# A change to a kernel

A Trainium2 kernel in raw Bass for eight cores. Each change is traced through the code before it is run; then its result is given, and at the end why.

## The inputs

From the reference program:

~~~python
kernel_name = 'mk_hybrid_d1_jaxref_r8_ac3e63'
~~~

The reference program's inputs, by name, type and shape, before any split over the cores:

~~~text
L0_attn_a_x: float32 [16, 512, 128]
L0_attn_a_qkv_w: float32 [128, 384]
L0_attn_a_qkv_b: float32 [384]
L0_attn_a_out_w: float32 [128, 128]
L0_attn_a_out_b: float32 [128]
L0_attn_b_qkv_w: float32 [128, 384]
L0_attn_b_qkv_b: float32 [384]
L0_attn_b_out_w: float32 [128, 128]
L0_attn_b_out_b: float32 [128]
L0_ffn_ln_gamma: float32 [128]
L0_ffn_ln_beta: float32 [128]
L0_ffn_fc1_q: int32 [128, 512]
L0_ffn_fc1_scales: float32 [1, 512]
L0_ffn_fc1_bias: float32 [512]
L0_ffn_fc2_q: int32 [512, 128]
L0_ffn_fc2_scales: float32 [4, 128]
L0_ffn_fc2_bias: float32 [128]
~~~

## The kernel

This version passes the check below.

~~~python
from contextlib import ExitStack
import concourse.bass as bass
from concourse import mybir
from concourse.alu_op_type import AluOpType as ALU
F32 = mybir.dt.float32
BF16 = mybir.dt.bfloat16
I32 = mybir.dt.int32
ACT = mybir.ActivationFunctionType
AX_X = mybir.AxisListType.X
P = 128
CORES = 8
BATCH, TOK, D = 16, 512, 128
SEQS = BATCH // CORES
HEADS, HD = 16, 8
ROT = HD // 2
FF = 512
LAYERS = 2
ITEMS = LAYERS * SEQS
HALVES = 2 * ITEMS
R = TOK // P
HR = R // 2
HT = TOK // 2
FC = FF // P
GROUPS = 4 * HALVES
STEPS = 4 * GROUPS
TERMS = 8
MAX_TERM = TERMS - 1
MAX_PARTS = 4
MAX_ROWS = 4 * MAX_PARTS
VCOLS = 32
VROW = HEADS * VCOLS + VCOLS
SCALE = HD ** -0.5
EPS = 1e-5
PAIRS_SWAPPED = [p ^ ROT for p in range(32)]
VEC_RING, ACT_RING, PBUF = 3, 4, 4
ROPE_ON_VECTOR = (0,)
SUM_ON_VECTOR = (0, 1)
SPLIT_ON_VECTOR = (0, 1)
LOADS = ((0, 2), (2, 4), (4, 8))
PICKED = (0, 2)
PICKS = LOADS[0][1]
WARM_UP = (11, 47)
WARM_STEPS = 11
PART_DMAS = 5
LAG, GAP = 8, 8
MAX_T, O_T = 3.6, 2.85
PV_T = 1.75
V_FIRST = 3.2
BEFORE = {"ln_stat": -1, "ln_in": 1, "x_t": 1.5, "qk": 3.5, "swap": 5.5, "rope": 5.5, "rope_sum": 6.55,
          "split_hi": 9.5, "split_rest": 9.6, "first_parts": 7.7, "split_mid": 10.5, "split_lo": 12.1,
          "other_parts": 12, "stack": 13, "v": 4.5}
BY_ITEM = ("first_parts", "other_parts", "stack")
SECOND_SEQUENCE = (4, 14)
BEHIND = {"x_biased": -6, "attn_t": 2.5, "out": 4, "ln_post": 5.5, "h_t": 8.5, "fc1": 10.5, "fc1_b": 11.5,
          "silu": 11.5, "silu_b": 12.6, "x2_base": 13.5, "fc2": 13.5, "next": 17.5}
SOON = (1, 3)
BEHIND_SOON = {"x_biased": -6, "attn_t": 2, "out": 3, "ln_post": 4, "h_t": 6.5, "fc1": 7.5, "fc1_b": 8.7, "silu": 9.5,
               "silu_b": 10.5, "x2_base": 7, "fc2": 11.5, "next": 12.5}
BEFORE_SOON = {"ln_stat": -0.9, "ln_in": 0.9, "x_t": 3, "qk": 4.2, "swap": 5, "rope": 6.2, "rope_sum": 6.25,
               "split_hi": 9, "split_rest": 9.6, "first_parts": 7.5, "split_mid": 10.6, "split_lo": 11.1,
               "other_parts": 11.5, "stack": 12.5, "v": 10}
def max_step(m):
    return m + (GAP if m >= STEPS // 2 else 0)
def exp_step(e):
    return max_step(e) + LAG
def schedule():
    jobs = []
    def at(time, kind, *index):
        jobs.append((time, len(jobs), (kind,) + index))
    def before(time, kind, u):
        if kind not in BY_ITEM:
            at(time, kind, u)
        elif u % 2:
            at(time, kind, u // 2)
    def gather(time, item):
        for pair in range(PICKS if item in PICKED else 0):
            for side in (1, 0):
                at(time + pair, "pick", item, pair, side)
    at(-50, "warm_up", 0)
    for n, kind in enumerate(BEFORE):
        for u in range(2):
            before(n - 40 if kind != "v" else V_FIRST + u, kind, u)
        if kind == "x_t":
            at(n - 40, "pick_tables")
        if kind == "qk":
            at(n - 40, "warm_up", 1)
    at(-2, "prepare")
    for m in range(WARM_STEPS):
        at(max_step(m) + 0.32, "spin", "before", 2)
    at(max_step(STEPS // 2) + 0.25, "spin", "beside", 10)
    for m in range(STEPS // 2 + 2, STEPS // 2 + GAP):
        at(max_step(m) + 0.32, "spin", "between", 2)
    last = exp_step(STEPS - 1)
    for dt in (0, 1):
        at(last + dt, "spin", "beside", 4)
    for dt, n in ((0.05, 4), (BEHIND_SOON["attn_t"] + 0.15, 3), (BEHIND_SOON["ln_post"] + 2.45, 6),
                  (BEHIND_SOON["h_t"] + 0.15, 2), (BEHIND_SOON["silu"] + 0.05, 2), (BEHIND_SOON["silu_b"] + 0.05, 6)):
        at(last + O_T + dt, "spin", "after", n)
    gather(-0.1, 0)
    for m in range(STEPS):
        at(max_step(m) + 0.3, "max", m)
        at(exp_step(m), "exp", m)
        at(exp_step(m | 1) + PV_T, "pv", m)
    for n in range(GROUPS):
        last = 4 * n + 3
        at(max_step(last) + 0.35, "split_max", n)
        at(max_step(last) + MAX_T, "max_t", n)
        if n % 2:
            at(exp_step(last) + PV_T + 0.05, "o_copy", n // 2)
            at(exp_step(last) + O_T, "o_t", n // 2)
    starts = {2 + n: SECOND_SEQUENCE[n] for n in range(2)}
    for u in range(HALVES):
        t = exp_step(16 * u + 15) + O_T
        behind = BEHIND_SOON if u in SOON else BEHIND
        for kind, dt in behind.items():
            if kind in ("fc1", "silu"):
                at(t + dt + 0.1, kind, u, 0)
            elif kind in ("fc1_b", "silu_b"):
                at(t + dt + 0.1, kind[:-2], u, 1)
            elif kind == "fc2" and u == HALVES - 2:
                at(exp_step(STEPS - 1) + O_T + BEHIND["out"] + 0.2, kind, u)
            elif kind != "next":
                at(t + dt + 0.1, kind, u)
        if u + 4 < HALVES:
            starts[u + 4] = t + behind["next"]
        else:
            at(t + BEHIND["next"] + 10, "store", u)
    for u, t in starts.items():
        for kind, dt in (BEFORE_SOON if u - 4 in SOON else BEFORE).items():
            before(t + dt + 0.1, kind, u)
            if kind == "other_parts" and u % 2:
                gather(t + dt + 0.2, u // 2)
    return [job for _, _, job in sorted(jobs)]
JOBS = schedule()
def places(uses):
    return {use: n for n, use in enumerate(use for job in JOBS for use in uses(job))}
VEC = places(lambda job: [job + (0,), job + (1,)] if job[0] == "max" else
             [job] if job[0] in ("v", "o_t", "out", "fc2") or job[0] == "pick" and job[3] == 0 else [])
ACTQ = places(lambda job: [job + (0,), job + (1,)] if job[0] == "exp" else
              [job] if job[0] in ("x_t", "qk", "max_t", "attn_t", "h_t", "fc1") or job[0] == "pick" and job[3] == 1 else [])
def term_slots(side, n):
    return slice(n, MAX_TERM, 3) if side else slice(3 * n, min(3 * n + 3, MAX_TERM))
def half_of(u):
    item, h = divmod(u, 2)
    return item, item % SEQS, item // SEQS, h
def spread(ap, n):
    return ap.unsqueeze(1).broadcast_to([ap.shape[0], n, ap.shape[1]])
def hybrid_layers(nc, x, w_attn, b_qk, b_v, b_out, gamma, beta, fc1_q, fc1_s, fc1_b, fc2_q, fc2_s, fc2_b,
                  cos_t, sin_t, ident_t, max_row_t, out):
    with ExitStack() as ctx:
        def sb(name, shape, dt=F32):
            return ctx.enter_context(nc.sbuf_tensor(name, shape, dt))
        def ps(name, shape, dt=F32):
            return ctx.enter_context(nc.psum_tensor(name, shape, dt))
        def sem(name):
            return ctx.enter_context(nc.semaphore(name))
        qk_dram = nc.dram_tensor("qk_dram", (2, P, TERMS, TOK), BF16, kind="Internal").ap()
        ident = sb("ident", [P, P])
        ident_bf = sb("ident_bf", [P, P], BF16)
        picker = sb("picker", [P, 2, 3, PICKS, P // TERMS, TERMS], BF16)
        max_row = sb("max_row", [P, 1])
        cos_sb = sb("cos_sb", [P, TOK])
        sin_sb = sb("sin_sb", [P, TOK])
        w_sb = sb("w_sb", [P, LAYERS, 4, D])
        qk_bias = sb("qk_bias", [P, LAYERS, 2])
        v_bias = sb("v_bias", [P, LAYERS, D])
        out_bias = sb("out_bias", [P, LAYERS, D])
        gamma_sb = sb("gamma_sb", [P, 1])
        beta_sb = sb("beta_sb", [P, 1])
        q1_int = sb("q1_int", [P, FF], I32)
        q2_int = sb("q2_int", [P, FC, D], I32)
        s1 = sb("s1", [P, FF])
        s2 = sb("s2", [P, FC, D])
        w1 = sb("w1", [P, FF])
        w2 = sb("w2", [P, FC, D])
        fc1_bias = sb("fc1_bias", [P, FC])
        fc2_bias = sb("fc2_bias", [P, D])
        fc2_bias_half = sb("fc2_bias_half", [P, D])
        neg_half = sb("neg_half", [P, HR])
        fill = sb("fill", [P, 2, HT], BF16)
        x_all = sb("x_all", [P, SEQS, R, D])
        stats_in = sb("stats_in", [P, 2, HR, 6])
        mv_in = sb("mv_in", [P, 2, HR, 2])
        var_in = sb("var_in", [P, 2, HR])
        rstd_in = sb("rstd_in", [P, 2, HR])
        xn = sb("xn", [P, 2, HR, D])
        xnT = sb("xnT", [P, 2, TOK])
        lin = sb("lin", [P, 2, 2, HT])
        swapped = sb("swapped", [P, 2, 2, HT])
        rope_a = sb("rope_a", [P, 2, 2, HT])
        rope_b = sb("rope_b", [P, 2, 2, HT])
        rotated = sb("rotated", [P, 2, 2, HT])
        rest = sb("rest", [P, 2, 2, HT])
        parts = sb("parts", [P, 2, 3, TOK], BF16)
        qk_stack = [sb(f"qk_stack{i}", [P, 2, HEADS // 2, TOK], BF16) for i in range(2)]
        q_stack, k_stack = [[stack[:, side] for stack in qk_stack] for side in range(2)]
        v_sb = [sb(f"v_sb{i}", [P, R, VROW]) for i in range(2)]
        neg_max = sb("neg_max", [P, 2, HR, 2, 2])
        max_parts = sb("max_parts", [P, 2, HR, 2, MAX_PARTS, 2], BF16)
        max_rest = sb("max_rest", [P, HR, 2, 2])
        max_rows = sb("max_rows", [MAX_ROWS, 2, HT], BF16)
        probs = sb("probs", [P, PBUF, 2, 2, HT])
        o_sb = sb("o_sb", [P, 2, HT])
        l_inv = sb("l_inv", [P, 2, HR, 8])
        attn = sb("attn", [P, 2, HR, D])
        attnT = sb("attnT", [P, 2, HT])
        x_biased = sb("x_biased", [P, 2, HR, D])
        x1 = sb("x1", [P, 2, HR, D])
        stats_post = sb("stats_post", [P, 2, HR, 6])
        mv_post = sb("mv_post", [P, 2, HR, 2])
        var_post = sb("var_post", [P, 2, 2, HR])
        rstd_post = sb("rstd_post", [P, 2, 2, HR])
        hn = sb("hn", [P, 2, HR, D])
        h0 = sb("h0", [P, HR, D])
        x1_h0 = sb("x1_h0", [P, HR, D])
        x2_base = sb("x2_base", [P, 2, HR, D])
        hT = sb("hT", [P, 2, HT])
        fc1_y = sb("fc1_y", [P, FC, HT])
        fc1_t = sb("fc1_t", [P, FC, HT])
        act_sb = sb("act_sb", [P, 2, FC, HT])
        vec_bank = [ps(f"vec_bank{i}", [P, TOK]) for i in range(VEC_RING)]
        act_bank = [ps(f"act_bank{i}", [P, TOK]) for i in range(ACT_RING)]
        o_bank = ps("o_bank", [P, TOK])
        ident_loaded = sem("ident_loaded")
        x_loaded = [sem(f"x_loaded{i}") for i in range(SEQS)]
        w_loaded = sem("w_loaded")
        tables_loaded = sem("tables_loaded")
        const_loaded = sem("const_loaded")
        picker_cleared = sem("picker_cleared")
        picker_ready = sem("picker_ready")
        v_cleared = sem("v_cleared")
        pool_setup = sem("pool_setup")
        fill_ready = sem("fill_ready")
        fill_written = sem("fill_written")
        ident_bf_ready = sem("ident_bf_ready")
        ffn_weights = sem("ffn_weights")
        vec_filled = sem("vec_filled")
        vec_read = sem("vec_read")
        act_filled = sem("act_filled")
        act_read = sem("act_read")
        ln_in_stat = sem("ln_in_stat")
        ln_in_rstd = sem("ln_in_rstd")
        xn_ready = sem("xn_ready")
        rope_products = [sem(f"rope_products{i}") for i in range(2)]
        swapped_ready = sem("swapped_ready")
        rope_sum = [sem(f"rope_sum{i}") for i in range(2)]
        qk_hi = [sem(f"qk_hi{i}") for i in range(2)]
        qk_split = [sem(f"qk_split{i}") for i in range(2)]
        parts_written = sem("parts_written")
        k_loaded = [sem(f"k_loaded{i}") for i in range(len(LOADS))]
        q_loaded = [sem(f"q_loaded{i}") for i in range(len(LOADS) + 1)]
        max_split = sem("max_split")
        rows_loaded = [sem(f"rows_loaded{i}") for i in range(2)]
        pv_done = sem("pv_done")
        o_copied = sem("o_copied")
        l_inverted = sem("l_inverted")
        x_biased_done = sem("x_biased_done")
        ln_post_stat = sem("ln_post_stat")
        ln_post_rstd = sem("ln_post_rstd")
        hn_ready = sem("hn_ready")
        x2_base_done = sem("x2_base_done")
        tanh_done = sem("tanh_done")
        silu_done = sem("silu_done")
        stored = sem("stored")
        block = ctx.enter_context(nc.Block())
        N_CONST, N_TABLES = 10, 3
        def x_half(seq, h):
            return x_all[:, seq, HR * h:HR * h + HR, :]
        def flat(ap):
            return ap.rearrange("p r d -> p (r d)")
        def x_ready(eng, u):
            _, seq, layer, _ = half_of(u)
            if layer == 0:
                eng.wait_ge(x_loaded[seq], 16)
            else:
                eng.wait_ge(vec_read, VEC["fc2", u - 4] + 1)
        def loads(i, item):
            gathered = i < len(LOADS) and LOADS[i][0] < PICKS
            return sum(not (gathered and n in PICKED) for n in range(item + 1))
        def stack_free(eng, item):
            if item >= 2:
                eng.wait_ge(act_filled, ACTQ["exp", 32 * (item - 1) - 1, 1] + 1)
        def v_heads(i):
            halves = v_sb[i][:, :, :].rearrange("p r (o x) -> p r o x", o=2)[:, :, :, 0:HEADS // 2 * VCOLS]
            return halves.rearrange("p r o (m c) -> p r o m c", c=VCOLS)
        def part(u, n):
            return parts[:, :, n, HT * (u % 2):HT * (u % 2) + HT]
        def rope(eng, u):
            h = u % 2
            cols = slice(HT * h, HT * h + HT)
            if u == 0:
                eng.wait_ge(tables_loaded, 16 * N_TABLES)
            eng.wait_ge(act_read, ACTQ["qk", u] + 1)
            if u >= 2:
                eng.wait_ge(rope_sum[h], u // 2)
            eng.tensor_tensor(rope_a[:, h], lin[:, h], spread(cos_sb[:, cols], 2), ALU.mult).then_inc(rope_products[h], 1)
            eng.wait_ge(swapped_ready, u + 1)
            eng.tensor_tensor(rope_b[:, h], swapped[:, h], spread(sin_sb[:, cols], 2), ALU.mult)\
                .then_inc(rope_products[h], 1)
        def rope_add(eng, u):
            h = u % 2
            eng.wait_ge(rope_products[h], 2 * (u // 2) + 2)
            if u >= 2:
                eng.wait_ge(qk_split[h], 3 * (u // 2))
            eng.tensor_tensor(rotated[:, h], rope_a[:, h], rope_b[:, h], ALU.add).then_inc(rope_sum[h], 1)
        def split_rest(eng, u):
            h = u % 2
            eng.wait_ge(qk_hi[h], u // 2 + 1)
            eng.tensor_tensor(rest[:, h], rotated[:, h], part(u, 0), ALU.subtract).then_inc(qk_split[h], 1)
        def split_lo(eng, u):
            h = u % 2
            eng.wait_ge(qk_split[h], 3 * (u // 2) + 2)
            eng.tensor_tensor(part(u, 2), rest[:, h], part(u, 1), ALU.subtract).then_inc(qk_split[h], 1)
        @block.sync
        def _(sp):
            def query_part_out(n, t, m):
                sp.dma_start(qk_dram[0, :, t:t + m, :], parts[:, 0, n:n + 1].to_broadcast([P, m, TOK]))\
                    .then_inc(parts_written, 16)
            def first_parts_out(item):
                if item:
                    for i, loaded in enumerate(k_loaded):
                        sp.wait_ge(loaded, 16 * loads(i, item - 1))
                    for i, loaded in enumerate(q_loaded):
                        sp.wait_ge(loaded, 16 * loads(i, item - 1))
                for hi in qk_hi:
                    sp.wait_ge(hi, item + 1)
                query_part_out(0, 0, 3)
                sp.dma_start(qk_dram[1, :, 6, :], parts[:, 1, 0]).then_inc(parts_written, 16)
            def other_parts_out(item):
                for split in qk_split:
                    sp.wait_ge(split, 3 * item + 2)
                query_part_out(1, 3, 3)
                for split in qk_split:
                    sp.wait_ge(split, 3 * item + 3)
                sp.dma_start(qk_dram[1, :, 0:6, :].rearrange("p (o n) t -> p o (n t)", o=2),
                             parts[:, 1].rearrange("p n t -> p (n t)").unsqueeze(1).broadcast_to([P, 2, 3 * TOK]))\
                    .then_inc(parts_written, 16)
                query_part_out(2, 6, 1)
            def stack_in(item):
                if item == 0:
                    sp.wait_ge(fill_written, 32)
                stack_free(sp, item)
                sp.wait_ge(parts_written, 16 * PART_DMAS * (item + 1))
                src = qk_dram.rearrange("w (p s d) t n -> (s d t) w p n", s=2, d=HD)
                stack = qk_stack[item % 2]
                low, high = slice(0, HT), slice(HT, TOK)
                picked = PICKS if item in PICKED else 0
                for i, (first, end) in enumerate(LOADS):
                    if first < picked:
                        continue
                    sp.dma_start(stack[:, 1, first:end, :], src[:, 1, first:end, :]).then_inc(k_loaded[i], 16)
                    sp.dma_start(stack[:, 0, first:end, low], src[:, 0, first:end, low]).then_inc(q_loaded[i], 16)
                sp.dma_start(stack[:, 0, picked:, high], src[:, 0, picked:, high]).then_inc(q_loaded[len(LOADS)], 16)
            sp.dma_start(x_all[:, 0].rearrange("p r d -> p (r d)"), x[0]).then_inc(x_loaded[0], 16)
            sp.dma_start(ident[:, :], ident_t).then_inc(ident_loaded, 16)
            sp.dma_start(w_sb[:, 0], w_attn[0]).then_inc(w_loaded, 16)
            sp.dma_start(qk_bias[:, :, :], b_qk.rearrange("l k w -> k l w")).then_inc(w_loaded, 16)
            sp.dma_start(cos_sb[:, :], cos_t).then_inc(tables_loaded, 16)
            sp.dma_start(sin_sb[:, :], sin_t).then_inc(tables_loaded, 16)
            sp.dma_start(max_row[:, :], max_row_t).then_inc(tables_loaded, 16)
            sp.dma_start(v_bias[:, :, :].rearrange("p l n -> p (l n)"), b_v.to_broadcast([P, LAYERS * D]))\
                .then_inc(w_loaded, 16)
            sp.wait_ge(fill_ready, 2)
            for s in range(2):
                sp.dma_start(qk_dram[s, :, MAX_TERM, :].rearrange("p (h n) -> p h n", h=2), spread(fill[:, s, :], 2))\
                    .then_inc(fill_written, 16)
            for seq in range(1, SEQS):
                sp.dma_start(x_all[:, seq].rearrange("p r d -> p (r d)"), x[seq]).then_inc(x_loaded[seq], 16)
            for layer in range(1, LAYERS):
                sp.dma_start(w_sb[:, layer], w_attn[layer]).then_inc(const_loaded, 16)
            for dst, src in (
                (out_bias[:, :, :].rearrange("p l n -> p (l n)"), b_out.to_broadcast([P, LAYERS * D])),
                (q1_int[:, :], fc1_q), (s1[:, :], fc1_s.to_broadcast([P, FF])),
                (q2_int[:, :, :], fc2_q.rearrange("(c p) n -> p c n", p=P)),
                (s2[:, :, :].rearrange("p c n -> p (c n)"), fc2_s.to_broadcast([P, FF])),
                (fc1_bias[:, :], fc1_b), (fc2_bias[:, :], fc2_b.to_broadcast([P, D])),
                (gamma_sb[:, :], gamma), (beta_sb[:, :], beta),
            ):
                sp.dma_start(dst, src).then_inc(const_loaded, 16)
            for job in JOBS:
                kind, u = job[0], job[1] if len(job) > 1 else None
                if kind == "first_parts":
                    first_parts_out(u)
                elif kind == "other_parts":
                    other_parts_out(u)
                elif kind == "stack":
                    stack_in(u)
                elif kind == "store":
                    _, seq, _, h = half_of(u)
                    sp.wait_ge(vec_read, VEC["fc2", u] + 1)
                    sp.dma_start(out[seq, :, HT * h:HT * h + HT], flat(x_half(seq, h))).then_inc(stored, 16)
            sp.wait_ge(stored, 16 * HALVES // LAYERS)
        @block.tensor
        def _(pe):
            def vec_slot(job):
                n = VEC[job]
                if n >= VEC_RING:
                    pe.wait_ge(vec_read, n + 1 - VEC_RING)
                return vec_bank[n % VEC_RING]
            def act_slot(use):
                n = ACTQ[use]
                if n >= ACT_RING:
                    pe.wait_ge(act_read, n + 1 - ACT_RING)
                return act_bank[n % ACT_RING]
            def transpose_half(dst, src):
                for r in range(HR):
                    mm = nc.tensor.transpose(dst[:, r * P:(r + 1) * P], src[:, r, :], ident[:, :])
                return mm
            def score_max(m):
                item, qt, a, g = m // 32, 2 * (m // 16 % 2) + m // 2 % 2, m % 2, m // 4 % 4
                for i, (first, _) in enumerate(LOADS):
                    if m % 32 == 2 * first and not (item in PICKED and first < PICKS):
                        pe.wait_ge(k_loaded[i], 16 * loads(i, item))
                        pe.wait_ge(q_loaded[i], 16 * loads(i, item))
                if m % 32 == 16:
                    pe.wait_ge(q_loaded[len(LOADS)], 16 * (item + 1))
                if item in PICKED and m % 32 < PICKS:
                    pe.wait_ge(act_read, ACTQ["pick", item, m % 32, 1] + 1)
                    pe.wait_ge(vec_read, VEC["pick", item, m % 32, 0] + 1)
                for s in range(2):
                    rows = slice(64 * s, 64 * s + 64)
                    nc.tensor.matmul(vec_slot(("max", m, s))[:, :], q_stack[item % 2][rows, 2 * g + a, qt * P:(qt + 1) * P],
                                     k_stack[item % 2][rows, 2 * g + a, :], start=True, stop=True).then_inc(vec_filled, 1)
            def score_exp(e):
                item, h, g, kc, n = e // 32, e // 16 % 2, e // 4 % 4, e % 4, e // 4
                if kc == 0:
                    pe.wait_ge(rows_loaded[n % 2], 16 * (n // 2 + 1))
                banks = [act_slot(("exp", e, s)) for s in range(2)]
                for a in range(2):
                    for s in range(2):
                        rows = slice(64 * s, 64 * s + 64)
                        mm = nc.tensor.matmul(banks[s][:, a * HT:(a + 1) * HT],
                                              k_stack[item % 2][rows, 2 * g + a, kc * P:(kc + 1) * P],
                                              q_stack[item % 2][rows, 2 * g + a, h * HT:(h + 1) * HT],
                                              start=True, stop=True)
                        if a == 1:
                            mm.then_inc(act_filled, 1)
            def weighted_sum(e):
                item, g, kc, n = e // 32, e // 4 % 4, e % 4, e // 4
                if e % 32 == 0:
                    pe.wait_ge(vec_read, VEC["v", 2 * item + 1] + 1)
                odd = n % 2
                if kc == 0 and not odd and n:
                    pe.wait_ge(o_copied, n // 2)
                pe.wait_ge(act_read, ACTQ["exp", e, 1] + 1)
                for a in range(2):
                    for s in range(2):
                        j = 2 * a + s
                        col = HEADS // 2 * VCOLS * odd + VCOLS * (4 * (g // 2) + j)
                        mm = nc.tensor.matmul(o_bank[32 * j:32 * j + 32, 0:HT], v_sb[item % 2][:, kc, col:col + VCOLS],
                                              probs[:, e % PBUF, s, a, :], start=kc == 0 and not odd,
                                              stop=kc == R - 1 and odd == 1)
                mm.then_inc(pv_done, 1)
            for job in JOBS:
                kind, u = job[0], job[1] if len(job) > 1 else None
                if kind == "warm_up":
                    pe.wait_ge(fill_ready, 2)
                    if u:
                        pe.wait_ge(act_read, ACTQ["qk", 1] + 1)
                    for _ in range(WARM_UP[u]):
                        nc.tensor.matmul(o_bank[:, :], fill[:, 0, 0:P], fill[:, :, :].rearrange("p s n -> p (s n)"),
                                         start=True, stop=True)
                elif kind == "spin":
                    _, place, count = job
                    if place == "between":
                        pe.wait_ge(o_copied, GROUPS // 4)
                    elif place == "after":
                        pe.wait_ge(o_copied, GROUPS // 2)
                    for _ in range(count):
                        if place == "beside":
                            nc.tensor.matmul(o_bank[:, HT:TOK], fill[:, 0, 0:P], fill[:, 0, :], start=False, stop=False,
                                             skip_group_check=True)
                        else:
                            nc.tensor.matmul(o_bank[:, :], fill[:, 0, 0:P], fill[:, :, :].rearrange("p s n -> p (s n)"),
                                             start=True, stop=True)
                elif kind == "pick":
                    _, item, pair, side = job
                    if job == ("pick", PICKED[0], 0, 1):
                        pe.wait_ge(picker_ready, 6)
                    for split in qk_split:
                        pe.wait_ge(split, 3 * (item + 1))
                    bank = act_slot(job) if side else vec_slot(job)
                    for n in range(3):
                        mm = nc.tensor.matmul(bank[:, :], picker[:, side, n, pair].rearrange("p a t -> p (a t)"),
                                              parts[:, side, n, :], start=n == 0, stop=n == 2)
                    mm.then_inc(act_filled if side else vec_filled, 1)
                elif kind == "max":
                    score_max(u)
                elif kind == "exp":
                    score_exp(u)
                elif kind == "pv":
                    weighted_sum(u)
                elif kind == "max_t":
                    if u == 0:
                        pe.wait_ge(ident_bf_ready, 1)
                    pe.wait_ge(max_split, 4 * (u + 1))
                    bank = act_slot(job)[:, 0:HT // 2].bitcast(BF16)
                    for r in range(HR):
                        mm = nc.tensor.transpose(bank[0:MAX_ROWS, r * P:(r + 1) * P],
                                                 max_parts[:, u % 2, r].rearrange("p s n a -> p (s n a)"), ident_bf[:, :])
                    mm.then_inc(act_filled, 1)
                elif kind == "o_t":
                    pe.wait_ge(o_copied, u + 1)
                    bank = vec_slot(job)
                    for r in range(HR):
                        mm = nc.tensor.transpose(bank[:, r * P:(r + 1) * P], o_sb[:, u % 2, r * P:(r + 1) * P],
                                                 ident[:, :])
                    mm.then_inc(vec_filled, 1)
                elif kind == "x_t":
                    if u == 0:
                        pe.wait_ge(ident_loaded, 16)
                    pe.wait_ge(xn_ready, u + 1)
                    transpose_half(act_slot(job), xn[:, u % 2]).then_inc(act_filled, 1)
                elif kind == "qk":
                    item, _, layer, h = half_of(u)
                    if item == 0:
                        pe.wait_ge(w_loaded, 48)
                    elif item == SEQS:
                        pe.wait_ge(const_loaded, 16 * N_CONST)
                    pe.wait_ge(act_read, ACTQ["x_t", u] + 1)
                    bank = act_slot(job)
                    for i in range(2):
                        mm = nc.tensor.matmul(bank[:, i * HT:(i + 1) * HT], w_sb[:, layer, i, :],
                                              xnT[:, item % 2, h * HT:(h + 1) * HT], start=True, stop=True)
                    mm.then_inc(act_filled, 1)
                elif kind == "v":
                    item, _, layer, h = half_of(u)
                    bank = vec_slot(job)
                    for r in range(HR):
                        t = (HR * h + r) * P
                        mm = nc.tensor.matmul(bank[:, r * P:(r + 1) * P], xnT[:, item % 2, t:t + P],
                                              w_sb[:, layer, 2, :], start=True, stop=True)
                    mm.then_inc(vec_filled, 1)
                elif kind == "attn_t":
                    pe.wait_ge(vec_read, VEC["o_t", 2 * u + 1] + 1)
                    transpose_half(act_slot(job), attn[:, u % 2]).then_inc(act_filled, 1)
                elif kind == "out":
                    _, _, layer, _ = half_of(u)
                    pe.wait_ge(act_read, ACTQ["attn_t", u] + 1)
                    bank = vec_slot(job)
                    for r in range(HR):
                        mm = nc.tensor.matmul(bank[:, r * P:(r + 1) * P], attnT[:, u % 2, r * P:(r + 1) * P],
                                              w_sb[:, layer, 3, :], start=True, stop=True)
                    mm.then_inc(vec_filled, 1)
                elif kind == "h_t":
                    pe.wait_ge(hn_ready, u + 1)
                    transpose_half(act_slot(job), hn[:, u % 2]).then_inc(act_filled, 1)
                elif kind == "fc1":
                    if u == 0:
                        pe.wait_ge(ffn_weights, 4)
                    pe.wait_ge(act_read, ACTQ["h_t", u] + 1)
                    bank = act_slot(job)
                    for i in range(2):
                        c = 2 * job[2] + i
                        mm = nc.tensor.matmul(bank[:, i * HT:(i + 1) * HT], w1[:, c * P:(c + 1) * P], hT[:, u % 2, :],
                                              start=True, stop=True)
                    mm.then_inc(act_filled, 1)
                elif kind == "fc2":
                    pe.wait_ge(silu_done, 2 * (u + 1))
                    bank = vec_slot(job)
                    for r in range(HR):
                        for c in range(FC):
                            mm = nc.tensor.matmul(bank[:, r * P:(r + 1) * P], act_sb[:, u % 2, c, r * P:(r + 1) * P],
                                                  w2[:, c, :], start=c == 0, stop=c == FC - 1)
                    mm.then_inc(vec_filled, 1)
        @block.scalar
        def _(act):
            for job in JOBS:
                kind, u = job[0], job[1] if len(job) > 1 else None
                if job in ACTQ:
                    act.wait_ge(act_filled, ACTQ[job] + 1)
                if kind == "exp":
                    if u >= PBUF:
                        act.wait_ge(pv_done, u + 1 - PBUF)
                    for s in range(2):
                        n = ACTQ["exp", u, s]
                        act.wait_ge(act_filled, n + 1)
                        nc.scalar.activation(probs[:, u % PBUF, s].rearrange("p a n -> p (a n)"),
                                             act_bank[n % ACT_RING][:, :], ACT.Exp, scale=SCALE).then_inc(act_read, 1)
                elif kind == "max_t":
                    if u >= 2:
                        act.wait_ge(rows_loaded[u % 2], 16 * (u // 2))
                    bank = act_bank[ACTQ[job] % ACT_RING][:, 0:HT // 2].bitcast(BF16)
                    nc.scalar.copy(max_rows[:, u % 2, :], bank[0:MAX_ROWS, :]).then_inc(act_read, 1)
                    half, g = divmod(u, 4)
                    item, _, _, h = half_of(half)
                    act.wait_ge(act_read, ACTQ[job] + 1)
                    act.dma_start(q_stack[item % 2][MAX_TERM::2 * TERMS, 2 * g:2 * g + 2, HT * h:HT * h + HT],
                                  max_rows[:, u % 2, :]).then_inc(rows_loaded[u % 2], 16)
                elif kind == "o_copy":
                    act.wait_ge(pv_done, 8 * (u + 1))
                    if u >= 2:
                        act.wait_ge(vec_filled, VEC["o_t", u - 2] + 1)
                    nc.scalar.copy(o_sb[:, u % 2, :], o_bank[:, 0:HT]).then_inc(o_copied, 1)
                elif kind == "x_t":
                    item, _, _, h = half_of(u)
                    if u >= 4:
                        act.wait_ge(vec_filled, VEC["v", u - 4] + 1)
                    nc.scalar.copy(xnT[:, item % 2, h * HT:(h + 1) * HT], act_bank[ACTQ[job] % ACT_RING][:, 0:HT])\
                        .then_inc(act_read, 1)
                elif kind == "qk":
                    _, _, layer, _ = half_of(u)
                    if u == 0:
                        act.wait_ge(w_loaded, 48)
                    if u >= 2:
                        act.wait_ge(rope_products[u % 2], 2 * (u // 2))
                    bank = act_bank[ACTQ[job] % ACT_RING]
                    for i in range(2):
                        ev = nc.scalar.activation(lin[:, u % 2, i, :], bank[:, i * HT:(i + 1) * HT], ACT.Identity,
                                                  bias=qk_bias[:, layer, i:i + 1])
                    ev.then_inc(act_read, 1)
                elif kind == "pick" and job[3] == 1:
                    _, item, pair, _ = job
                    if item == PICKED[0]:
                        act.wait_ge(tables_loaded, 16 * N_TABLES)
                    stack_free(act, item)
                    nc.scalar.activation(k_stack[item % 2][:, pair, :], act_bank[ACTQ[job] % ACT_RING][:, :], ACT.Identity,
                                         bias=max_row[:, 0:1]).then_inc(act_read, 1)
                elif kind == "split_hi":
                    if u >= 2 and u // 2 - 1 in PICKED:
                        act.wait_ge(act_filled, ACTQ["pick", u // 2 - 1, PICKS - 1, 1] + 1)
                        act.wait_ge(vec_filled, VEC["pick", u // 2 - 1, PICKS - 1, 0] + 1)
                    if u >= 2:
                        act.wait_ge(parts_written, 16 * PART_DMAS * (u // 2))
                    act.wait_ge(rope_sum[u % 2], u // 2 + 1)
                    nc.scalar.copy(part(u, 0), rotated[:, u % 2]).then_inc(qk_hi[u % 2], 1)
                elif kind == "attn_t":
                    if u >= 2:
                        act.wait_ge(vec_filled, VEC["out", u - 2] + 1)
                    nc.scalar.copy(attnT[:, u % 2, :], act_bank[ACTQ[job] % ACT_RING][:, 0:HT]).then_inc(act_read, 1)
                elif kind == "h_t":
                    if u == 0:
                        act.wait_ge(const_loaded, 16 * N_CONST)
                    if u >= 2:
                        act.wait_ge(act_filled, ACTQ["fc1", u - 2, 1] + 1)
                    nc.scalar.activation(hT[:, u % 2, :], act_bank[ACTQ[job] % ACT_RING][:, 0:HT], ACT.Identity,
                                         bias=beta_sb[:, 0:1], scale=gamma_sb[:, 0:1]).then_inc(act_read, 1)
                elif kind == "fc1":
                    pair = slice(2 * job[2], 2 * job[2] + 2)
                    if u:
                        act.wait_ge(silu_done, 2 * (u - 1) + job[2] + 1)
                    bank = act_bank[ACTQ[job] % ACT_RING]
                    for i in range(2):
                        c = 2 * job[2] + i
                        ev = nc.scalar.activation(fc1_y[:, c, :], bank[:, i * HT:(i + 1) * HT], ACT.Identity,
                                                  bias=fc1_bias[:, c:c + 1])
                    ev.then_inc(act_read, 1)
                    act.wait_ge(act_read, ACTQ[job] + 1)
                    nc.scalar.activation(fc1_t[:, pair, :], fc1_y[:, pair, :], ACT.Tanh, scale=0.5).then_inc(tanh_done, 1)
        @block.vector
        def _(dve):
            nc.vector.memset(fill[:, 0, :], 0.0).then_inc(fill_ready, 1)
            nc.vector.memset(fill[:, 1, :], 1.0).then_inc(fill_ready, 1)
            def ln_stats(stats, mean_var, src, u, stat):
                for r in range(HR):
                    st = nc.vector.bn_stats(stats[:, u % 2, r, :], src[:, r, :])
                st.then_inc(stat, 1)
                dve.wait_ge(stat, 2 * u + 1)
                for r in range(HR):
                    ag = nc.vector.bn_aggr(mean_var[:, u % 2, r, :], stats[:, u % 2, r, :])
                ag.then_inc(stat, 1)
            for job in JOBS:
                kind, u = job[0], job[1] if len(job) > 1 else None
                bank = None
                if job in VEC:
                    dve.wait_ge(vec_filled, VEC[job] + 1)
                    bank = vec_bank[VEC[job] % VEC_RING]
                if kind == "max":
                    n, qt, a = u // 4, u // 2 % 2, u % 2
                    if u % 4 == 0 and n >= 2:
                        dve.wait_ge(max_split, 4 * (n - 1))
                    for s in range(2):
                        place = VEC["max", u, s]
                        dve.wait_ge(vec_filled, place + 1)
                        nc.vector.tensor_reduce(neg_max[:, n % 2, qt, s:s + 1, a], vec_bank[place % VEC_RING][:, :], AX_X,
                                                ALU.max, negate=True).then_inc(vec_read, 1)
                elif kind == "pick" and job[3] == 0:
                    _, item, pair, _ = job
                    stack_free(dve, item)
                    nc.vector.tensor_copy(q_stack[item % 2][:, pair, :], bank[:, :]).then_inc(vec_read, 1)
                elif kind == "pick_tables":
                    dve.wait_ge(ident_loaded, 16)
                    dve.wait_ge(picker_cleared, 1)
                    for side in range(2):
                        for n in range(3):
                            dst = picker[:, side, n, :, :, term_slots(side, n)]
                            nc.vector.tensor_copy(dst, ident[:, 0:PICKS * P // TERMS].rearrange("p (a w) -> p a w", a=PICKS)
                                                  .unsqueeze(3).broadcast_to(list(dst.shape))).then_inc(picker_ready, 1)
                elif kind == "v":
                    item, _, layer, h = half_of(u)
                    if u == 0:
                        dve.wait_ge(v_cleared, 4)
                        dve.wait_ge(w_loaded, 48)
                    if item >= 2:
                        dve.wait_ge(pv_done, 32 * (item - 1))
                    for r in range(HR):
                        ev = nc.vector.tensor_tensor(
                            v_heads(item % 2)[:, HR * h + r, :, :, 0:HD],
                            bank[:, r * P:(r + 1) * P].rearrange("p (o m d) -> p o m d", o=2, d=HD),
                            v_bias[:, layer, :].rearrange("p (o m d) -> p o m d", o=2, d=HD), ALU.add)
                    ev.then_inc(vec_read, 1)
                elif kind == "o_t":
                    half, g = divmod(u, 2)
                    rows = bank[:, 0:HT].rearrange("p (r j c) -> p r j c", r=HR, c=VCOLS // 2)
                    if g == 0 and half >= 2:
                        dve.wait_ge(act_filled, ACTQ["attn_t", half - 2] + 1)
                    nc.vector.reciprocal(l_inv[:, u % 2], rows[:, :, :, HD]).then_inc(l_inverted, 1)
                    dve.wait_ge(l_inverted, u + 1)
                    nc.vector.tensor_tensor(
                        attn[:, half % 2, :, 64 * g:64 * g + 64].rearrange("p r (j d) -> p r j d", d=HD),
                        rows[:, :, :, 0:HD], l_inv[:, u % 2].unsqueeze(3).broadcast_to([P, HR, 8, HD]), ALU.mult)\
                        .then_inc(vec_read, 1)
                elif kind == "out":
                    dve.wait_ge(x_biased_done, u + 1)
                    if u >= 2:
                        dve.wait_ge(x2_base_done, 3 * (u - 1))
                    nc.vector.tensor_tensor(flat(x1[:, u % 2]), bank[:, 0:HT], flat(x_biased[:, u % 2]), ALU.add)\
                        .then_inc(vec_read, 1)
                    dve.wait_ge(vec_read, VEC[job] + 1)
                    ln_stats(stats_post, mv_post, x1[:, u % 2], u, ln_post_stat)
                elif kind == "ln_post":
                    dve.wait_ge(ln_post_rstd, 4 * u + 2)
                    if u >= 2:
                        dve.wait_ge(act_filled, ACTQ["h_t", u - 2] + 1)
                    for r in range(HR):
                        nm = nc.vector.tensor_scalar(hn[:, u % 2, r, :], x1[:, u % 2, r, :], mv_post[:, u % 2, r, 0:1],
                                                     rstd_post[:, u % 2, 1, r:r + 1], ALU.subtract, ALU.mult)
                    nm.then_inc(hn_ready, 1)
                elif kind == "silu":
                    i = job[2]
                    pair = slice(2 * i, 2 * i + 2)
                    dve.wait_ge(tanh_done, 2 * u + i + 1)
                    if i == 0 and u >= 2:
                        dve.wait_ge(vec_filled, VEC["fc2", u - 2] + 1)
                    nc.vector.scalar_tensor_tensor(
                        out=act_sb[:, u % 2, pair, :].rearrange("p c n -> p (c n)"),
                        in0=fc1_t[:, pair, :].rearrange("p c n -> p (c n)"), scalar=1.0,
                        in1=fc1_y[:, pair, :].rearrange("p c n -> p (c n)"),
                        op0=ALU.add, op1=ALU.mult).then_inc(silu_done, 1)
                elif kind == "fc2":
                    _, seq, _, h = half_of(u)
                    dve.wait_ge(x2_base_done, 3 * (u + 1))
                    nc.vector.tensor_tensor(flat(x_half(seq, h)), bank[:, 0:HT], flat(x2_base[:, u % 2]), ALU.add)\
                        .then_inc(vec_read, 1)
                elif kind == "ln_stat":
                    _, seq, _, h = half_of(u)
                    x_ready(dve, u)
                    if u >= 2:
                        dve.wait_ge(xn_ready, u - 1)
                    ln_stats(stats_in, mv_in, x_half(seq, h), u, ln_in_stat)
                elif kind == "ln_in":
                    _, seq, _, h = half_of(u)
                    dve.wait_ge(ln_in_rstd, 2 * (u + 1))
                    if u >= 2:
                        dve.wait_ge(act_filled, ACTQ["x_t", u - 2] + 1)
                    for r in range(HR):
                        nm = nc.vector.tensor_scalar(xn[:, u % 2, r, :], x_all[:, seq, HR * h + r, :],
                                                     mv_in[:, u % 2, r, 0:1], rstd_in[:, u % 2, r:r + 1],
                                                     ALU.subtract, ALU.mult)
                    nm.then_inc(xn_ready, 1)
                elif kind == "swap":
                    h = u % 2
                    dve.wait_ge(act_read, ACTQ["qk", u] + 1)
                    if u >= 2:
                        dve.wait_ge(rope_products[h], 2 * (u // 2))
                    nc.vector.stream_shuffle(swapped[:, h].rearrange("p w t -> p (w t)"),
                                             lin[:, h].rearrange("p w t -> p (w t)"), PAIRS_SWAPPED)\
                        .then_inc(swapped_ready, 1)
                elif kind == "split_mid":
                    h = u % 2
                    dve.wait_ge(qk_split[h], 3 * (u // 2) + 1)
                    nc.vector.tensor_copy(part(u, 1), rest[:, h]).then_inc(qk_split[h], 1)
                elif kind == "rope" and u in ROPE_ON_VECTOR:
                    rope(nc.vector, u)
                elif kind == "rope_sum" and u in SUM_ON_VECTOR:
                    rope_add(nc.vector, u)
                elif kind == "split_rest" and u in SPLIT_ON_VECTOR:
                    split_rest(nc.vector, u)
                elif kind == "split_lo" and u in SPLIT_ON_VECTOR:
                    split_lo(nc.vector, u)
                elif kind == "prepare":
                    dve.wait_ge(ident_loaded, 16)
                    nc.vector.tensor_copy(ident_bf[:, :], ident[:, :]).then_inc(ident_bf_ready, 1)
        @block.gpsimd
        def _(pool):
            nc.gpsimd.memset(neg_half[:, :], -0.5).then_inc(pool_setup, 1)
            nc.gpsimd.memset(picker[:, :, :, :, :, :], 0.0).then_inc(picker_cleared, 1)
            for i in range(2):
                nc.gpsimd.memset(max_parts[:, i, :, :, MAX_PARTS - 1, :], 0.0).then_inc(pool_setup, 1)
            pool.wait_ge(pool_setup, 3)
            def clear_v():
                for i in range(2):
                    nc.gpsimd.memset(v_sb[i][:, :, :], 0.0).then_inc(v_cleared, 1)
                pool.wait_ge(v_cleared, 2)
                for i in range(2):
                    for o in range(2):
                        ones = nc.gpsimd.memset(v_heads(i)[:, :, o, :, HD:HD + 1], 1.0)
                    ones.then_inc(v_cleared, 1)
            for job in JOBS:
                kind, u = job[0], job[1] if len(job) > 1 else None
                if kind == "ln_stat":
                    pool.wait_ge(ln_in_stat, 2 * (u + 1))
                    if u >= 2:
                        pool.wait_ge(xn_ready, u - 1)
                    nc.gpsimd.tensor_scalar(var_in[:, u % 2], mv_in[:, u % 2, :, 1], EPS, None, ALU.add)\
                        .then_inc(ln_in_rstd, 1)
                    pool.wait_ge(ln_in_rstd, 2 * u + 1)
                    nc.gpsimd.tensor_tensor(rstd_in[:, u % 2], var_in[:, u % 2], neg_half[:, :], ALU.pow)\
                        .then_inc(ln_in_rstd, 1)
                    if u == 1:
                        clear_v()
                elif kind == "rope" and u not in ROPE_ON_VECTOR:
                    rope(nc.gpsimd, u)
                elif kind == "rope_sum" and u not in SUM_ON_VECTOR:
                    rope_add(nc.gpsimd, u)
                elif kind == "split_rest" and u not in SPLIT_ON_VECTOR:
                    split_rest(nc.gpsimd, u)
                elif kind == "split_lo" and u not in SPLIT_ON_VECTOR:
                    split_lo(nc.gpsimd, u)
                elif kind == "prepare":
                    pool.wait_ge(const_loaded, 16 * N_CONST)
                    nc.gpsimd.tensor_scalar(w1[:, :], q1_int[:, :], -128.0, None, ALU.add).then_inc(ffn_weights, 1)
                    nc.gpsimd.tensor_scalar(w2[:, :, :], q2_int[:, :, :], -128.0, 0.25, ALU.add, ALU.mult)\
                        .then_inc(ffn_weights, 1)
                    nc.gpsimd.tensor_scalar(fc2_bias_half[:, :], fc2_bias[:, :], 0.5, None, ALU.mult)
                    pool.wait_ge(ffn_weights, 2)
                    nc.gpsimd.tensor_tensor(w1[:, :], w1[:, :], s1[:, :], ALU.mult).then_inc(ffn_weights, 1)
                    nc.gpsimd.tensor_tensor(w2[:, :, :], w2[:, :, :], s2[:, :, :], ALU.mult).then_inc(ffn_weights, 1)
                elif kind == "split_max":
                    n = 4 * u
                    part, whole = max_parts[:, u % 2], neg_max[:, u % 2]
                    pool.wait_ge(vec_read, VEC["max", n + 3, 1] + 1)
                    if u >= 2:
                        pool.wait_ge(act_filled, ACTQ["max_t", u - 2] + 1)
                    nc.gpsimd.tensor_copy(part[:, :, :, 0, :], whole).then_inc(max_split, 1)
                    pool.wait_ge(max_split, n + 1)
                    nc.gpsimd.tensor_tensor(max_rest[:, :, :, :], whole, part[:, :, :, 0, :], ALU.subtract)\
                        .then_inc(max_split, 1)
                    pool.wait_ge(max_split, n + 2)
                    nc.gpsimd.tensor_copy(part[:, :, :, 1, :], max_rest[:, :, :, :]).then_inc(max_split, 1)
                    pool.wait_ge(max_split, n + 3)
                    nc.gpsimd.tensor_tensor(part[:, :, :, 2, :], max_rest[:, :, :, :], part[:, :, :, 1, :],
                                            ALU.subtract).then_inc(max_split, 1)
                elif kind == "x_biased":
                    _, seq, layer, h = half_of(u)
                    if u == 0:
                        pool.wait_ge(const_loaded, 16 * N_CONST)
                    x_ready(pool, u)
                    if u >= 2:
                        pool.wait_ge(vec_read, VEC["out", u - 2] + 1)
                    nc.gpsimd.tensor_tensor(x_biased[:, u % 2], x_half(seq, h), spread(out_bias[:, layer, :], HR), ALU.add)\
                        .then_inc(x_biased_done, 1)
                elif kind == "ln_post":
                    var, terms = mv_post[:, u % 2, :, 1], var_post[:, u % 2]
                    pool.wait_ge(ln_post_stat, 2 * (u + 1))
                    nc.gpsimd.tensor_scalar(terms[:, 1], var, 1.0 + EPS, EPS * EPS, ALU.mult, ALU.add)\
                        .then_inc(ln_post_rstd, 1)
                    pool.wait_ge(ln_post_rstd, 4 * u + 1)
                    nc.gpsimd.tensor_tensor(rstd_post[:, u % 2, 1], terms[:, 1], neg_half[:, :], ALU.pow)\
                        .then_inc(ln_post_rstd, 1)
                    nc.gpsimd.tensor_scalar(terms[:, 0], var, EPS, None, ALU.add).then_inc(ln_post_rstd, 1)
                    pool.wait_ge(ln_post_rstd, 4 * u + 3)
                    nc.gpsimd.tensor_tensor(rstd_post[:, u % 2, 0], terms[:, 0], neg_half[:, :], ALU.pow)\
                        .then_inc(ln_post_rstd, 1)
                elif kind == "x2_base":
                    if u == 0:
                        pool.wait_ge(ffn_weights, 4)
                    pool.wait_ge(ln_post_rstd, 4 * (u + 1))
                    for r in range(HR):
                        nm = nc.gpsimd.tensor_scalar(h0[:, r, :], x1[:, u % 2, r, :], mv_post[:, u % 2, r, 0:1],
                                                     rstd_post[:, u % 2, 0, r:r + 1], ALU.subtract, ALU.mult)
                    nm.then_inc(x2_base_done, 1)
                    pool.wait_ge(x2_base_done, 3 * u + 1)
                    nc.gpsimd.tensor_tensor(x1_h0[:, :, :], x1[:, u % 2], h0[:, :, :], ALU.add).then_inc(x2_base_done, 1)
                    pool.wait_ge(x2_base_done, 3 * u + 2)
                    if u >= 2:
                        pool.wait_ge(vec_read, VEC["fc2", u - 2] + 1)
                    nc.gpsimd.tensor_tensor(x2_base[:, u % 2], x1_h0[:, :, :], spread(fc2_bias_half[:, :], HR), ALU.add)\
                        .then_inc(x2_base_done, 1)
def kernel(**inputs):
    import numpy as np
    from concourse import bacc
    from concourse.bass_utils import run_bass_kernel_spmd
    a = {n: np.asarray(v) for n, v in inputs.items()}
    cols = (np.arange(HEADS)[:, None] * HD + np.concatenate([np.arange(i, HD, 2) for i in range(2)])[None]).ravel()
    heads = np.arange(HEADS).reshape(2, 2, 4)
    v_cols = (heads.transpose(1, 0, 2).reshape(HEADS, 1) * HD + np.arange(HD)[None]).ravel()
    o_rows = (heads.transpose(0, 2, 1).reshape(HEADS, 1) * HD + np.arange(HD)[None]).ravel()
    w_attn, b_qk, b_v, b_out = [], [], [], []
    for n in ("L0_attn_a", "L0_attn_b"):
        w, wo, b = a[f"{n}_qkv_w"], a[f"{n}_out_w"], a[f"{n}_qkv_b"]
        q, k, v = w[:, 0:D], w[:, D:2 * D], w[:, 2 * D:3 * D]
        w_attn.append(np.stack([q[:, cols], k[:, cols], v[:, v_cols], wo[o_rows]], axis=1))
        b_qk.append(np.stack([b[0:D][cols], b[D:2 * D][cols]], axis=1))
        b_v.append(b[2 * D:3 * D][v_cols])
        b_out.append(a[f"{n}_out_b"])
    freqs = (np.float32(10000.0) ** (np.arange(0, HD, 2.0, dtype=np.float32) / HD)).astype(np.float32)
    angles = np.arange(TOK, dtype=np.float32)[:, None] * freqs[None, :]
    order = (np.arange(P)[None, :] * R + np.arange(R)[:, None]).ravel()
    cos, sin = np.cos(angles)[order].T, np.sin(angles)[order].T
    cos_t = np.tile(np.concatenate([cos, cos]), (HEADS, 1)).astype(np.float32)
    sin_t = np.tile(np.concatenate([-sin, sin]), (HEADS, 1)).astype(np.float32)
    x = a["L0_attn_a_x"].reshape(CORES, SEQS, P, R * D)
    shared = {
        "w_attn": np.stack(w_attn), "b_qk": np.stack(b_qk), "b_v": np.concatenate(b_v)[None], "b_out": np.concatenate(b_out)[None],
        "gamma": a["L0_ffn_ln_gamma"].reshape(D, 1), "beta": a["L0_ffn_ln_beta"].reshape(D, 1),
        "fc1_q": a["L0_ffn_fc1_q"], "fc1_s": a["L0_ffn_fc1_scales"].reshape(1, FF),
        "fc1_b": a["L0_ffn_fc1_bias"].reshape(FC, P).T,
        "fc2_q": a["L0_ffn_fc2_q"], "fc2_s": a["L0_ffn_fc2_scales"].reshape(1, FC * D),
        "fc2_b": a["L0_ffn_fc2_bias"].reshape(1, D),
        "cos_t": cos_t, "sin_t": sin_t, "ident_t": np.eye(P, dtype=np.float32),
        "max_row_t": (np.arange(P) % TERMS == MAX_TERM).astype(np.float32)[:, None],
    }
    shared = {f"in_{n}": np.ascontiguousarray(v) for n, v in shared.items()}
    maps = [{"in_x": np.ascontiguousarray(x[core]), **shared} for core in range(CORES)]
    nc = bacc.Bacc("TRN2", target_bir_lowering=False, num_devices=1)
    args = [nc.dram_tensor(n, v.shape, mybir.dt.from_np(v.dtype), kind="ExternalInput").ap() for n, v in maps[0].items()]
    args.append(nc.dram_tensor("out_0", (SEQS, P, R * D), F32, kind="ExternalOutput").ap())
    nc.disable_value_cache = True
    hybrid_layers(nc, *args)
    r = run_bass_kernel_spmd(nc, maps, core_ids=list(range(CORES)))
    return np.concatenate([res["out_0"] for res in r.results]).reshape(BATCH, TOK, D)
~~~

## The check

Each version is built for the chip and then run in the instruction-level simulator with its race detector on. The run must end, and the outputs must be finite and agree with the reference within bounds. A version can fail by a data race, a semaphore race, a deadlock, NaN or inf, wrong values, a read of memory that it has not written, or a refusal by the build. The simulator fills memory that was never written with NaN and refuses most reads of bytes that still belong to an earlier tile.

## Change 1, to the kernel above

~~~diff
--- before.py
+++ after.py
@@ -42,8 +42,8 @@
 WARM_UP = (11, 47)
 WARM_STEPS = 11
 PART_DMAS = 5
-LAG, GAP = 8, 8
-MAX_T, O_T = 3.6, 2.85
+LAG, GAP = 9, 8
+MAX_T, O_T = 2.6, 2.85
 PV_T = 1.75
 V_FIRST = 3.2
 BEFORE = {"ln_stat": -1, "ln_in": 1, "x_t": 1.5, "qk": 3.5, "swap": 5.5, "rope": 5.5, "rope_sum": 6.55,
@@ -88,8 +88,9 @@
     for m in range(WARM_STEPS):
         at(max_step(m) + 0.32, "spin", "before", 2)
     at(max_step(STEPS // 2) + 0.25, "spin", "beside", 10)
-    for m in range(STEPS // 2 + 2, STEPS // 2 + GAP):
-        at(max_step(m) + 0.32, "spin", "between", 2)
+    for m in range(STEPS // 2, STEPS // 2 + LAG):
+        if max_step(m) > exp_step(STEPS // 2 - 1) + PV_T:
+            at(max_step(m) + 0.32, "spin", "between", 2)
     last = exp_step(STEPS - 1)
     for dt in (0, 1):
         at(last + dt, "spin", "beside", 4)
~~~

### Trace

1. The diff, hunk by hunk.
   - Constants: `LAG` goes from 8 to 9, so every `exp`, `pv`, `o_copy`, `o_t` and every job timed from them moves one step later. `MAX_T` goes from 3.6 to 2.6, so `max_t` (bank in `act_bank`, `max_rows`, DMA into row 7 of `q_stack`) moves one step earlier.
   - Spin loop: the "between" spins on `o_bank` now run over `range(64, 73)` under a time test. No shape, semaphore count or buffer depth changes. VEC and ACTQ places are recomputed from the new `JOBS`.

2. All five engines walk the same `JOBS` list. A wait is therefore safe from deadlock if it names work of an earlier job, or earlier work of its own job. The relations that moved need checking.

3. Does `max_t` still follow its inputs and precede its user? For group n, `split_max` is at max_step(4n+3)+0.35, `max_t` at +2.6, and the first exp at max_step(4n)+9, against 5.6 for `max_t`. Group 0: 3.35, 5.6, 9. Group 16: 75.35, 77.6, 81. Group 31: 135.35, 137.6, 141. The PE waits `max_split >= 4*(u+1)`, and exp waits `rows_loaded[n % 2]` at 16*(n//2+1). Order holds.

4. Can the earlier row DMA overwrite row 7 while a max matmul reads it? The DMA follows `act_read` of `max_t`, whose transpose follows `max_split`, which follows `vec_read` of the group's fourth max. It writes only pairs 2g, 2g+1 and half h, and all four max steps reading those columns are finished. For `max_rows`, `act.wait_ge(rows_loaded[u % 2], 16 * (u // 2))` also keeps each slot's DMAs one at a time, so partial increments of two DMAs cannot mix.

5. `probs` has four slots. exp u waits for pv(u-4), timed no later than exp_step(u-3)+1.75, which is 1.25 before exp u. The gap between halves only widens this.

6. Do later units still arrive before their scores? starts[4] = 15+9+2.85+17.5 = 44.35; starts[5] = 31+9+2.85+12.5 = 55.35; starts[6] = 76.35; starts[7] = 87.35. For item 2, split_lo(5) is at 66.55, the picks at 67.05 and 68.05, the stack at 67.95, and max 64 at 72.3. For item 3 the stack is at 99.95 and max 96 at 104.3. The stack reuse waits name exp 31 (step 40) and exp 63 (step 72), both earlier.

7. V buffers: v(4) at 48.95 waits for pv 31 at 41.75. v(6) at 80.95 waits for pv 63 at 73.75. pv 64 at 83.75 needs v(5) at 65.45; pv 96 at 115.75 needs v(7) at 97.45. Each named producer is earlier.

8. Layer hand-over: fc2(1) is at t+11.6 and ln_stat(5) at t+11.7, both measured from the same t, so the shift leaves them alone. fc2(6) remains after silu_b(6), at exp_step(127)+7.05 against exp_step(127)-0.45.

9. `o_bank`, early spins: the last "before" spin is at 10.32. The first pv is now at 11.75, and its `start` matmuls come later in the PE's queue. The Trainium skill's PSUM page says matmul writes land in issue order.

10. Could the ten "beside" spins at 72.25 spoil an open sum or meet the ScalarE read? pv 60/61 are at 71.75 and pv 62/63 at 73.75, so the sum is open. The spins use `start=False`, columns 256 to 511, and clear no written bits. pv 56 has already waited `o_copied >= 7`, and copy 7 needs pv 63, which follows. No reader is present. The final ones at 144 and 145 sit before pv 126/127 at 145.75; pv 120 waited for copy 15.

11. The new "between" test: exp_step(63)+1.75 = 73.75, so m = 64 and 65 (72, 73) are dropped and m = 66 to 72 remain, at 74.32 to 80.32. These start the whole bank. All are behind pv 63 and the copy at 73.8, and they wait `o_copied >= 8`. That is exactly copies 0 to 7. Without the test, spins at 72.32 would have cleared the open sum; the `if` excludes them. pv 64 at 83.75 starts the bank afresh afterward, so the added m = 72 spin harms nothing.

12. Rings: each PE fill waits for reads of earlier places, consumed by one engine in that same list order. exp takes two banks of four, and the two before them were read by earlier jobs. No cycle arises.

13. Weighing: no fault was met. The riskiest access is the "between" start on `o_bank`, closed by `pe.wait_ge(o_copied, GROUPS // 4)` together with the time test. The forecast is a pass.

Verdict before the run: it passes the check (chance of passing: 94 in 100).

### Result

The version passed the check.

## Why change 1 passed

A near version failed with a data race:

~~~text
PsumBankConflict: PSUM bank conflict (core 0): Activation READ(o_bank) and the earlier PE WRITE(o_bank) both use PSUM bank 7, partitions 0-31, and nothing orders them: the earlier instruction is PE instruction #890 and engine Activation is only synchronized with PE instructions through #880.
Prior Instruction I-1572 :  PE Matmult out=[dt.float32@o_bank_set+256:[[512, 128], [1, 256]]] in=[dt.bfloat16@fill_set:[[512, 128], [1, 256]], dt.bfloat16@fill_set:[[512, 128], [1, 128]]] start_tensor_calc=False stop_tensor_calc=False tile_size=(128, 128) tile_position=(0, 0) 
[cut]
~~~

From that version to this one:

~~~diff
--- before.py
+++ after.py
@@ -43,5 +43,5 @@
 WARM_STEPS = 11
 PART_DMAS = 5
-LAG, GAP = 9, 10
+LAG, GAP = 9, 8
 MAX_T, O_T = 2.6, 2.85
 PV_T = 1.75
~~~

The risky access is the ten-matmul `"beside"` spin at `max_step(STEPS // 2) + 0.25`, which writes `o_bank[:, HT:TOK]` without waiting on `o_copied`. Only its place in the PE's order protects ScalarE's read of that bank.

Here it sits at 64+8+0.25 = 72.25. pv 62/63 follow at 63+9+1.75 = 73.75. The copy at 73.8 waits `act.wait_ge(pv_done, 8 * (u + 1))`, which is 64 for u = 7. The Trainium skill's PSUM page says matmuls complete in program order, so pv 63's increment covers the spins. The previous copy is closed by pv 56's `o_copied` wait for 7.

The near version has `GAP = 10`. The spins move to 74.25, behind pv 63, which stays at 73.75. Its message names Activation's READ of `o_bank` against a PE write at `o_bank_set+256` with `start_tensor_calc=False`: the spin. PE #890 against #880 is a gap of ten, likely the ten spins after pv 63's last matmul.

Deciding rule, from the message and the PSUM page: a PE write and a ScalarE read of one bank and quadrant need an order, even at disjoint columns.

On a chip. No chip run of this version is shown, and a pass in the simulator leaves that open.

The trace in hindsight. Step 10 decided it: spins at 72.25, pv 62/63 at 73.75, and "copy 7 needs pv 63, which follows".

Step 10 is false in "pv 120 waited for copy 15". With its own indexing from 0, the wait for count 15 covers copies 0 to 14; copy 15 needs pv 127.

Step 11 is false in "spins at 72.32 would have cleared the open sum". They would first stop at `pe.wait_ge(o_copied, GROUPS // 4)`, while the eighth copy needs pv 63, queued behind them: a deadlock (not run).

Step 13 put the chief risk on the "between" spins, which carry a wait; the unguarded "beside" spins were riskier. The pass settles, for the simulator, the step 6 and 7 arrivals.

To carry over. When a change shifts lag or gap constants in a schedule, recompute the place of each PSUM filler matmul that has no wait, relative to the last matmul whose semaphore releases another engine's read of that bank.
